# A change to a kernel

A Trainium2 kernel in raw Bass. Each change is traced through the code before it is run; then its result is given, and at the end why.

## The inputs

From the reference program:

~~~python
kernel_name = 'mk_adaln_attn_ffn_d1_seqx_r4_589c89'
~~~

The reference program's inputs, by name, type and shape:

~~~text
x: float32 [8, 512, 256]
fside_16xSxS_0: float32 [16, 512, 512]
cond_64: float32 [8, 64]
mask_BxS_bk0: bool [8, 512]
L0_cond_g_in: float32 [256]
L0_cond_null_attn_bias: float32 [16]
L0_cond_Wq: float32 [256, 1024]
L0_cond_Wkv: float32 [256, 128]
L0_cond_Wo: float32 [1024, 256]
L0_cond_g_out: float32 [256]
L0_attn_Wq: float32 [256, 256]
L0_attn_bq: float32 [256]
L0_attn_Wdown: float32 [256, 64]
L0_attn_bdown: float32 [64]
L0_attn_Wup: float32 [64, 512]
L0_attn_bup: float32 [512]
L0_attn_Wout: float32 [256, 256]
L0_attn_bout: float32 [256]
L0_cond2_wt: float32 [8, 256]
L0_cond2_wg: float32 [8, 64]
L0_cond2_w_gate: float32 [8, 256, 128]
L0_cond2_w_up: float32 [8, 256, 128]
L0_cond2_w_down: float32 [8, 128, 256]
L0_cond2_sw_gate: float32 [256, 256]
L0_cond2_sw_up: float32 [256, 256]
L0_cond2_sw_down: float32 [256, 256]
L0_ffn_in_proj_w: float32 [768, 256]
L0_ffn_in_proj_b: float32 [768]
L0_ffn_out_proj_w: float32 [256, 256]
L0_ffn_out_proj_b: float32 [256]
L0_ffn_ln1_g: float32 [256]
L0_ffn_ln1_b: float32 [256]
L0_ffn_ln2_g: float32 [256]
L0_ffn_ln2_b: float32 [256]
L0_ffn_w_group: float32 [256, 4]
L0_ffn_b_group: float32 [4]
L0_ffn_w_expert: float32 [4, 256, 2]
L0_ffn_b_expert: float32 [4, 2]
L0_ffn_w1: float32 [8, 256, 512]
L0_ffn_b1: float32 [8, 512]
L0_ffn_w2: float32 [8, 512, 256]
L0_ffn_b2: float32 [8, 256]
~~~

## The kernel

This version passes the check below. Parts that the changes do not touch are left out, as marked.

~~~python
from contextlib import ExitStack
import numpy as np
import concourse.bass as bass
from concourse import mybir
F32 = mybir.dt.float32
# ... lines 6 to 11 stand in the diff
P = 128
NB = 8
S = 512
NT = 4
D = 256
H = 16
DH = 64
NN = NB * NT
EPS = 1e-5
NEG = -1.0e30
CAUSAL = [0, 128, 384, 768, 1280]
# ... lines 23 to 36 left out
class Counts:
# ... lines 38 to 40 left out
        self.idle, self.over, self.count, self.landed = {True: [], False: []}, set(), {}, []
# ... lines 42 to 49 left out
    def did(self, name, *key):
        step = 16 if name[:2] in ("d_", "i_") else 1
        if not self.real:
            if name not in self.sem:
                self.begin(name)
            i = self.sem[name][0]
            self.count[i] += step
            assert key not in self.value[name], (name, key)
            self.value[name][key] = self.count[i]
        return self.sem[name][1], step
    def mark(self):
        self.landed.append([(name, *list(v)[-1]) for name, v in self.value.items() if name[:2] in ("d_", "i_")])
    def retire(self):
        for name in list(self.sem):
            if name not in self.over:
                self.over.add(name)
                self.idle[name[:2] == "i_"].append(self.sem[name])
# ... lines 67 to 69 left out
    def wait_ge(self, *conds):
        if not self.c.real:
            return
        want = {}
        flat = list(conds)
        while flat:
            x = flat.pop(0)
            if isinstance(x, list):
                flat = x + flat
            elif x is not None:
                i, sem = self.c.sem[x[0]]
                v = self.c.value[x[0]][x[1:]]
                if v > max(self.seen.get(i, 0), want.get(i, (0, 0))[0]):
                    want[i] = (v, sem)
        for i, (v, sem) in want.items():
            self.e.wait_ge(sem, v)
            self.seen[i] = v
class Cell:
    def __init__(self, ap, *over):
        self.ap, self.over = ap, list(over)
class Use:
    def __init__(self, i, cell):
        self.i, self.ap, self.room = i, cell.ap, cell.over
class Ring:
    def __init__(self, cells):
        self.cells = [c if isinstance(c, Cell) else Cell(c) for c in cells]
        self.n, self.taken = 0, {}
    def take(self, key, *over):
        if key not in self.taken:
            i = self.n % len(self.cells)
            self.n += 1
            self.taken[key] = Use(i, self.cells[i])
            self.cells[i].over = list(over)
        return self.taken[key]
    def of(self, key):
        return self.taken[key] if key in self.taken else Use(0, self.cells[0])
class Arena:
    def __init__(self, nc, start, end):
        self.nc, self.start, self.pos, self.end = nc, start, start, end
    def __call__(self, name, shape, dt=F32):
        size = int(np.prod(shape[1:])) * mybir.dt.size(dt)
        at = (self.pos + 31) // 32 * 32
# ... lines 112 to 123 left out
def at(name, *key):
    return (name, *key)
def merge(*streams):
    done, out = [0] * len(streams), []
# ... lines 128 to 137 left out
def weave(*streams):
    done = [0] * len(streams)
    total = max(n for _, n in streams)
    for k in range(1, total + 1):
        out = []
        for i, (g, n) in enumerate(streams):
            while done[i] < n * k // total:
                done[i] += 1
                out += next(g, [])
        yield out
    rest = [x for g, _ in streams for part in g for x in part]
    if rest:
        yield rest
def cols(t):
# ... lines 152 to 161 stand in the diff
    yield [("turn_x", b, 0)]
    yield [("turn_x", b, 1)]
    yield [("keys", b)]
    yield [("vals", b)]
def head_steps(b):
    yield [("turn_h", b, 0)]
    yield [("turn_h", b, 1)]
    yield [("lat", b)]
    def front(t):
        yield [("q2", b, t)]
        yield [("kv2", b, t)]
    def middle(t):
        for u in range(4):
            yield [("hs", b, t, u)]
        yield [("hs_soft", b, t)]
        yield [("hs_sum", b, t)]
        for u in range(4):
            yield [("hv", b, t, u)]
        yield [("hv_end", b, t)]
    def back(t):
        yield [("turn_o", b, t)]
        yield []
        yield [("x1", b, t)]
    for i in range(NT + 2):
        parts = []
        if i >= 2:
            parts.append((back(i - 2), 3))
        if i < NT:
            parts.append((front(i), 2))
        if 1 <= i <= NT:
            parts.append((middle(i - 1), 11))
# ... lines 193 to 262 stand in the diff
    k.order1, k.tail1 = order_one()
# ... lines 264 to 275 stand in the diff
    k.awq = sb("w_awq", [P, 2, D])
    k.bq = sb("w_bq", [P, D])
    k.wd = sb("w_wd", [P, 2, DH])
    k.bd = sb("w_bd", [DH, 1])
    k.wup = sb("w_wup", [DH + 1, 512])
    k.wout = sb("w_wout", [P, 2, D])
    k.bout = sb("w_bout", [P, D])
    k.tmpA = sb("prod", [P, 3072])
# ... lines 284 to 308 stand in the diff
    k.latT = sb("latT", [DH + 1, S])
    k.qs = Ring([sb(f"qs{i}", [P, D]) for i in range(3)])
    k.kvs = Ring([sb(f"kvs{i}", [P, 2, D]) for i in range(3)])
    k.sc = Ring([sb(f"sc{i}", [P, D]) for i in range(2)])
# ... lines 313 to 316 left out
    k.ob.cells[0].over = [at("nvwo_mm", 0)]
    k.ob.cells[1].over = [at("d_zx", 0), at("d_ze", 0)]
# ... lines 319 to 322 left out
        cell.over = [at("wn1", 0), at("wn1", 1)]
    for step, *key in k.order1 + k.tail1:
        if step in ("hs", "hv"):
# ... lines 326 to 330 left out
    k.rS = Ring([k.ps[:, i, :] for i in (0, 1, 2, 3)])
    k.rM = Ring([k.ps[:, i, :] for i in (4, 7)])
    k.acc = [k.ps[:, i, :] for i in (5, 6)]
def ln_tiles(sb, tag, n):
    return [dict(st=sb(f"{tag}st{i}", [P, NT, 6]), mv=sb(f"{tag}mv{i}", [P, NT, 2]),
                 ve=sb(f"{tag}ve{i}", [P, NT]), rs=sb(f"{tag}rs{i}", [P, NT])) for i in range(n)]
def sync_one(k, sp, w):
    ins, did = k.ins, k.c.did
    xv = ins["x"].rearrange("b (t p) d -> b p t d", p=P)
    wkv = ins["cond_wkv"].rearrange("(c p) n -> p c n", p=P)
    nvc = ins["cond"][1:2, :].rearrange("a d -> d a")
    def once(name, dst, src):
        sp.dma_start(dst, src).then_inc(*did("d_" + name, 0))
    once("ident", cols(k.ident), ins["c_ident"])
# ... lines 345 to 351 stand in the diff
    for j in range(2):
        sp.dma_start(k.nv[DH * j:DH * j + DH, :], nvc).then_inc(*did("d_nv", j))
    once("wo", cols(k.wo), ins["cond_wo"].rearrange("(c p) n -> p c n", p=P))
    once("gout", cols(k.gout), ins["g_out"])
    once("awq", cols(k.awq), ins["attn_wq"].rearrange("(c p) n -> p c n", p=P))
    once("bq", cols(k.bq), row(ins["attn_bq"]))
    once("wd", cols(k.wd), ins["attn_wdown"].rearrange("(c p) n -> p c n", p=P))
    once("bdn", cols(k.bd), ins["attn_bdown"].rearrange("(n o) -> n o", o=1))
    sp.dma_start(k.wup[0:DH, :], ins["attn_wup"]).then_inc(*did("d_wup", 0))
    sp.dma_start(k.wup[DH:DH + 1, :], ins["attn_bup"].rearrange("(o n) -> o n", o=1)).then_inc(*did("d_wup", 1))
    once("wout", cols(k.wout), ins["attn_wout"].rearrange("(c p) n -> p c n", p=P))
    once("bout", cols(k.bout), row(ins["attn_bout"]))
    sync_one_steps(k, sp, w, k.order1)
def sync_one_steps(k, sp, w, order):
    ins, did = k.ins, k.c.did
    xv = ins["x"].rearrange("b (t p) d -> b p t d", p=P)
    for step, *key in order:
        if step == "keys":
            b = key[0]
            if b + 1 < NB:
                w.wait_ge(at("turn_x", b, 0), at("turn_x", b, 1))
# ... lines 373 to 379 stand in the diff
            for name, d in (("d_zx", k.xsd), ("d_ze", k.xed)):
                sp.dma_start(d.rearrange("(n p) d -> p n d", p=P), z.broadcast_to([P, d.shape[0] // P, D])).then_inc(*did(name, 0))
        elif step == "turn_o":
            b, t = key
            x = k.xr.of((b, t))
            w.wait_ge(x.room)
            sp.dma_start(x.ap[:, :], ins["x"][b, t * P:(t + 1) * P, :]).then_inc(*did(f"d_xr{t % 2}", b, t))
        elif step == "x1":
            b, t = key
            w.wait_ge(at("x1", b, t))
            sp.dma_start(k.x1d[b * NT + t], k.xr.of((b, t)).ap[:, :]).then_inc(*did(f"d_x1_{t % 2}", b, t))
def tensor_one(k, pe, w, order):
    did, ident = k.c.did, k.ident
    for step, *key in order:
        if step == "turn_x":
            b, c = key
            m = k.rM.take(("turn_x", b, c), at("xnT", b, c))
            w.wait_ge(at("d_ident", 0), m.room)
            for t in range(NT):
                w.wait_ge(at("norm_x", b, t))
                i = pe.transpose(m.ap[:, t * P:(t + 1) * P], k.xin[:, t, c * P:(c + 1) * P], ident[:, :])
            i.then_inc(*did("turn_x", b, c))
        elif step == "keys":
# ... lines 403 to 411 stand in the diff
            m = k.rM.take(("vals", b), at("vcp", b), at("snl", b))
            xn = k.xnT.of(b)
            w.wait_ge(at("xnT", b, 0), at("xnT", b, 1), at("d_wv", 0), at("wnull", 0), at("wnull", 1), m.room)
            for t in range(NT):
                for c in range(2):
# ... lines 417 to 423 stand in the diff
        elif step == "fold_value":
            m = k.rM.take(("fold",), at("nvwo", 0))
            w.wait_ge(at("nvb", 15), at("d_wo", 0), m.room)
            for c in range(8):
                i = pe.matmul(m.ap[0:H, 0:D], k.nvb[:, c, :], k.wo[:, c, :], start=(c == 0), stop=(c == 7))
# ... lines 429 to 465 stand in the diff
                    pt = k.ptb.of((b, 2 * p + j))
# ... lines 467 to 476 stand in the diff
            w.wait_ge(at("oc", b, p), at("d_wo", 0))
            if p == 0 and b:
                w.wait_ge([at("norm_o", b - 1, t) for t in range(NT)])
            for t in range(NT):
                i = pe.matmul(k.acc[t // 2][:, t % 2 * D:(t % 2 + 1) * D], o.ap[:, t * P:(t + 1) * P], k.wo[:, p, :],
                              start=(p == 0 and t % 2 == 0), stop=False, skip_group_check=True)
            i.then_inc(*did("wo", b, p))
        elif step == "pn_turn":
            b = key[0]
            m = k.rM.take(("pn", b), at("pnT", b))
# ... lines 487 to 493 stand in the diff
            w.wait_ge(at("pnT", b), at("nvwo", 0))
            for j in range(2):
                i = pe.matmul(k.acc[u][:, j * D:(j + 1) * D], k.pnT[:, (2 * u + j) * P:(2 * u + j + 1) * P], k.nvwo[:, :],
                              start=False, stop=True, skip_group_check=True)
            i.then_inc(*did("null", b, u))
        elif step == "turn_h":
            b, c = key
            m = k.rM.take(("turn_h", b, c), at("hT", b, c))
            w.wait_ge([at("norm_o", b, t) for t in range(NT)], m.room)
            for t in range(NT):
                i = pe.transpose(m.ap[:, t * P:(t + 1) * P], k.hn[:, t, c * P:(c + 1) * P], ident[:, :])
# ... lines 505 to 540 left out
def vector_one(k, dv, w, order):
    did = k.c.did
    rM, rS = k.rM, k.rS
    for step, *key in order:
# ... lines 545 to 550 left out
        elif step == "fold_key":
            w.wait_ge(at("d_wq", 0), at("d_nk", 0))
            for c in range(2):
                t3 = k.tmpA[:, c * 1024:(c + 1) * 1024].rearrange("p (h d) -> p h d", h=H)
                q3 = k.wq[:, c, :].rearrange("p (h d) -> p h d", h=H)
                dv.tensor_tensor(t3, q3, k.nk[:, :].unsqueeze(1).broadcast_to([P, H, DH]), ALU.mult).then_inc(*did("wn0", c))
                w.wait_ge(at("wn0", c))
                dv.tensor_reduce(k.wnull[:, c, :], t3, AX, ALU.add).then_inc(*did("wn1", c))
                w.wait_ge(at("wn1", c))
                dv.tensor_scalar(k.wnull[:, c, :], k.wnull[:, c, :], 0.125, None, ALU.mult).then_inc(*did("wnull", c))
        elif step == "fold_value":
            dv.memset(k.nvb, 0.0).then_inc(*did("nvb0", 0))
            w.wait_ge(at("nvb0", 0), at("d_nv", 0), at("d_nv", 1))
            for c in range(8):
                for j in range(2):
                    dv.tensor_copy(k.nvb[DH * j:DH * j + DH, c, 2 * c + j:2 * c + j + 1],
                                   k.nv[DH * j:DH * j + DH, :]).then_inc(*did("nvb", 2 * c + j))
            w.wait_ge(at("nvwo_mm", 0))
# ... lines 569 to 614 stand in the diff
                w.wait_ge(at("null", b - 1, 1))
            dv.tensor_copy(k.pnT[:, :], rM.of(("pn", b)).ap[0:H, :]).then_inc(*did("pnT", b))
        elif step == "null":
            b, u = key
            w.wait_ge(at("null", b, u))
            if b:
                w.wait_ge([at("norm_o", b - 1, 2 * u + j) for j in range(2)])
            ln_stats(k, dv, w, "lno", key, k.lno[u], [k.acc[u][:, 0:D], k.acc[u][:, D:2 * D]])
        elif step == "norm_o":
# ... lines 624 to 628 left out
            for j in range(2):
                dv.tensor_scalar(k.hn[:, 2 * u + j, :], k.acc[u][:, j * D:(j + 1) * D], n["mv"][:, j, 0:1], n["rs"][:, j:j + 1],
                                 ALU.subtract, ALU.mult).then_inc(*did("norm_o", b, 2 * u + j))
        elif step == "q2":
# ... lines 633 to 635 left out
            dv.tensor_tensor(q.ap[:, :], rM.of(("q2", b, t)).ap[:, 0:D], k.bq[:, :], ALU.add).then_inc(*did("q2b", b, t))
        elif step in ("hs", "hv"):
# ... lines 638 to 642 left out
        elif step == "hs_soft":
# ... lines 644 to 650 left out
            dv.tensor_tensor(s3, s3, sm.ap[:, 0, :].unsqueeze(2).broadcast_to([P, H, H]), ALU.subtract).then_inc(*did("hs_d", b, t))
        elif step == "hs_sum":
# ... lines 653 to 655 left out
            dv.tensor_reduce(sm.ap[:, 1, :], heads(s.ap[:, :]), AX, ALU.add).then_inc(*did("hs_s", b, t))
            w.wait_ge(at("hs_s", b, t))
            dv.reciprocal(sm.ap[:, 2, :], sm.ap[:, 1, :]).then_inc(*did("hs_c", b, t))
        elif step == "hv_end":
# ... lines 660 to 663 left out
            dv.tensor_tensor(o3, o3, sm.ap[:, 2, :].unsqueeze(2).broadcast_to([P, H, 16]), ALU.mult).then_inc(*did("hv_n", b, t))
        elif step == "x1":
# ... lines 666 to 668 left out
            dv.tensor_tensor(x.ap[:, :], rM.of(("x1", b, t)).ap[:, 0:D], x.ap[:, :], ALU.add).then_inc(*did("x1", b, t))
def ln_stats(k, dv, w, tag, key, n, srcs):
    did = k.c.did
# ... lines 672 to 677 left out
    dv.tensor_scalar(n["ve"][:, 0:len(srcs)], n["mv"][:, 0:len(srcs), 1], EPS, None, ALU.add).then_inc(*did(tag + "_ve", *key))
# ... lines 679 to 682 left out
def product(k, e, w, step, b, t, u):
# ... lines 684 to 694 left out
    e.tensor_tensor(out, one, two, ALU.mult).then_inc(*k.c.did(*product_done(step, b, t, u)))
def product_sum(k, dv, w, step, b, t, u):
# ... lines 697 to 704 left out
    dv.tensor_reduce(heads(dst.ap[:, :])[:, 4 * u:4 * u + 4, :], src, AX, ALU.add).then_inc(*k.c.did(step + "_r", b, t, u))
# ... lines 706 to 711 left out
def scalar_one(k, ac, w, order):
    did = k.c.did
    rM, rS = k.rM, k.rS
    for step, *key in order:
        if step == "turn_x":
            b, c = key
            xn = k.xnT.take(b, at("kmm", b), at("vmm", b), at("qmm", b, 7))
            w.wait_ge(at("turn_x", b, c), at("d_gin", 0), xn.room)
            ac.activation(xn.ap[:, c, :], rM.of(("turn_x", b, c)).ap, ACT.Identity, scale=k.gin[:, c:c + 1]).then_inc(*did("xnT", b, c))
        elif step == "norm_x":
            b, n = key[0], k.lnx[0]
            w.wait_ge(at("lnx_nm", b))
            for t in range(NT):
                ac.activation(k.xin[:, t, :], k.xin[:, t, :], ACT.Identity, bias=k.nmr[:, t:t + 1],
# ... lines 726 to 767 stand in the diff
            i = ac.activation(pt.ap[:, KEYCOL[kt]:KEYCOL[kt] + n], m.ap[:, 0:n], ACT.Copy)
            if lot == 1:
                i = ac.activation(pt.ap[:, KEYCOL[3]:KEYCOL[4]], m.ap[:, n:n + P], ACT.Copy)
            i.then_inc(*did("ptc", b, h, lot))
        elif step == "turn_h":
# ... lines 773 to 776 left out
            ac.activation(k.hT[:, c, :], rM.of(("turn_h", b, c)).ap, ACT.Identity, scale=k.gout[:, c:c + 1]).then_inc(*did("hT", b, c))
        elif step == "lat":
# ... lines 779 to 782 left out
            ac.activation(k.latT[0:DH, :], rM.of(("lat", b)).ap[0:DH, :], ACT.Identity, bias=k.bd[:, :]).then_inc(*did("latT", b))
        elif step == "kv2":
# ... lines 785 to 788 left out
            ac.activation(heads(kv.ap[:, 0, :]), m4[:, :, 0, :], ACT.Copy).then_inc(*did("kv2c", b, t, 0))
            ac.activation(kv.ap[:, 1, :].rearrange("p (d g) -> p g d", g=H), m4[:, :, 1, :], ACT.Copy).then_inc(*did("kv2c", b, t, 1))
        elif step == "hs_soft":
# ... lines 792 to 794 left out
            ac.activation(s.ap[:, :], s.ap[:, :], ACT.Exp, scale=0.25).then_inc(*did("hs_e", b, t))
        elif step == "turn_o":
# ... lines 797 to 799 left out
            ac.activation(ot.ap[:, :, :], rM.of(("turn_o", b, t)).ap[:, 0:D].rearrange("p (c k) -> p c k", c=2),
                          ACT.Copy).then_inc(*did("oT", b, t))
def gpsimd_one(k, po, w, order):
    did = k.c.did
    for step, *key in order:
        if step == "causal":
            g = key[0]
            w.wait_ge(at(f"d_bias{g}", NT - 1))
            for t in range(NT):
                d = k.bias[:, 2 * g:2 * g + 2, CAUSAL[t] + P * t:CAUSAL[t + 1]]
                po.affine_select(out=d, in_=d, compare_op=ALU.is_ge, fill=NEG, base=0, pattern=[[0, 2], [-1, P]],
                                 channel_multiplier=1).then_inc(*did("causal", g, t))
        elif step == "ln_x":
            n = k.lnx[0]
            w.wait_ge(at("lnx_ve", *key), at("mhalf", 0))
            po.tensor_tensor(n["rs"][:, 0:NT], n["ve"][:, 0:NT], k.mhalf[:, 0:NT], ALU.pow).then_inc(*did("lnx_rs", *key))
            w.wait_ge(at("minus", 0))
            po.tensor_tensor(k.nmr[:, :], n["mv"][:, :, 0], k.minus[:, :], ALU.mult).then_inc(*did("lnx_ne", *key))
            w.wait_ge(at("lnx_rs", *key), at("lnx_ne", *key))
            po.tensor_tensor(k.nmr[:, :], k.nmr[:, :], n["rs"][:, 0:NT], ALU.mult).then_inc(*did("lnx_nm", *key))
        elif step == "null":
            n = k.lno[key[1]]
            w.wait_ge(at("lno_ve", *key), at("mhalf", 0))
            po.tensor_tensor(n["rs"][:, 0:2], n["ve"][:, 0:2], k.mhalf[:, 0:2], ALU.pow).then_inc(*did("lno_rs", *key))
        elif step == "clear":
            po.memset(k.obs[1][:, :], 0.0).then_inc(*did("zero", 0))
        elif step in ("hs", "hv"):
# ... lines 827 to 829 left out
        elif step == "turn_o":
# ... lines 831 to 833 left out
            po.tensor_tensor(x.ap[:, :], x.ap[:, :], k.bout[:, :], ALU.add).then_inc(*did("xb", b, t))
# ... lines 835 to 867 left out
    sb, low = Arena(nc, k.split, k.hi), Arena(nc, k.base + 17 * 1024, k.split)
# ... lines 869 to 875 left out
    k.before = sb("ew_before", [P, E8, E8])
# ... lines 877 to 925 left out
    did = k.c.did
# ... lines 927 to 952 left out
def tensor_two(k, pe, w, order):
    did, ident = k.c.did, k.ident
# ... lines 955 to 1064 left out
    did, z = k.c.did, k.slots[tag]
# ... lines 1066 to 1093 left out
    did, z, ns = k.c.did, k.slots[tag], n + 7
# ... lines 1095 to 1114 left out
    did = k.c.did
# ... lines 1116 to 1122 left out
        elif step in ("r_soft", "r_rank", "r_cnt", "r_oh"):
# ... lines 1124 to 1177 left out
    did = k.c.did
# ... lines 1179 to 1215 left out
    did, ins = k.c.did, k.ins
# ... lines 1217 to 1330 left out
        for kt in range(NT + 1):
# ... lines 1332 to 1370 left out
def setup_three(k, nc, ins):
    sb = Arena(nc, k.end2, k.hi)
# ... lines 1373 to 1380 left out
    k.part = Ring(parts)
    k.part.cells[0].over = [at(f"d_kone{i}", 3) for i in range(8)]
# ... lines 1383 to 1389 left out
        k.va.cells[i].over = [at("m_va1", i)]
    k.mmx = Ring([sb(f"m_mx{i}", [P, NT, H]) for i in range(2)])
    k.mhl = sb("m_mhl", [4, 2, S], F32R)
    k.pt = Ring([sb(f"m_pt{i}", [P, G4, S]) for i in range(2)])
    k.of = sb("m_of", [P, S])
    k.rc = sb("m_rc", [P, NT, G4])
# ... lines 1396 to 1401 left out
    half = 4 * G4 * S * 4
# ... lines 1403 to 1410 left out
    did = k.c.did
# ... lines 1412 to 1461 left out
def tensor_three(k, pe, w, order):
    did, ident = k.c.did, k.ident
    for step, *key in order:
# ... lines 1465 to 1501 left out
        elif step == "m_st":
            b, g, kt, j = key
# ... lines 1504 to 1507 left out
        elif step == "m_av":
            b, g, kt = key
# ... lines 1510 to 1540 left out
    did = k.c.did
# ... lines 1542 to 1610 left out
def scalar_three(k, ac, w, order):
    did, ins = k.c.did, k.ins
    for step, *key in order:
# ... lines 1614 to 1630 left out
        elif step == "m_st":
            b, g, kt, j = key
# ... lines 1633 to 1653 left out
    did = k.c.did
# ... lines 1655 to 1683 left out
            po.tensor_tensor(n["rs"][:, 0:1], n["ve"][:, 0:1], k.mhalf[:, 0:1], ALU.pow).then_inc(*did("lnm_rs", b, t))
# ... lines 1685 to 1710 left out
    sb = Spaces(*k.spare)
# ... lines 1712 to 1745 left out
    did = k.c.did
# ... lines 1747 to 1775 left out
def tensor_four(k, pe, w, order):
    did, ident = k.c.did, k.ident
# ... lines 1778 to 1848 left out
    did = k.c.did
# ... lines 1850 to 1893 left out
                dv.scalar_tensor_tensor(k.hxr[:, z, :], k.x2[:, z, :], n["rs"][:, i:i + 1], k.hxr[:, z, :],
                                        ALU.mult, ALU.add).then_inc(*did("h_res", b, i))
def gating(k, dv, w, g):
    did = k.c.did
# ... lines 1898 to 1912 left out
    dv.tensor_tensor(xl, xl, qwide(1), ALU.subtract).then_inc(*did("hg_sub", g))
    w.wait_ge(at("hg_exp", g))
    dv.tensor_reduce(col(2), gl, AX, ALU.add)
    dv.tensor_reduce(quad(3), xl, AX, ALU.add).then_inc(*did("hg_add", g))
    w.wait_ge(at("hg_add", g))
    dv.reciprocal(col(4), col(2))
    dv.reciprocal(quad(5), quad(3)).then_inc(*did("hg_rec", g))
    w.wait_ge(at("hg_rec", g))
    dv.tensor_tensor(gl, gl, wide(4), ALU.mult)
    dv.tensor_tensor(xl, xl, qwide(5), ALU.mult).then_inc(*did("hg_p", g))
# ... lines 1923 to 1929 left out
    for i in range(G):
        dv.tensor_tensor(s_[:, 9:13, :, i].rearrange("p j t -> p t j"), quad(7),
                         k.hbefore[:, i, 0:G].unsqueeze(1).broadcast_to([P, n, G]), ALU.mult).then_inc(*did("hg_cnt", g, i))
    for i in range(G):
        w.wait_ge(at("hg_cnt", g, i))
        dv.tensor_reduce(s_[:, 8, :, i], s_[:, 9:13, :, i].rearrange("p j t -> p t j"), AX, ALU.add).then_inc(*did("hg_num", g, i))
# ... lines 1936 to 1938 left out
    dv.tensor_tensor(quad(7), quad(7), quad(8), ALU.mult).then_inc(*did("hg_w", g, 1))
    w.wait_ge(at("hg_w", g, 1))
    dv.tensor_tensor(quad(7), quad(7), wide(6), ALU.mult).then_inc(*did("hg_w", g, 2))
    dv.tensor_tensor(quad(3), xl[:, :, :, 0], xl[:, :, :, 1], ALU.is_ge).then_inc(*did("hg_ge", g))
    w.wait_ge(at("hg_w", g, 2), at("hg_topx", g))
    dv.tensor_tensor(quad(7), quad(7), quad(1), ALU.mult).then_inc(*did("hg_w", g, 3))
    w.wait_ge(at("hg_w", g, 3), at("hg_ge", g))
    dv.tensor_tensor(pairs[:, :, :, 0], quad(7), quad(3), ALU.mult).then_inc(*did("hg_w", g, 4))
    w.wait_ge(at("hg_w", g, 4))
    dv.tensor_tensor(pairs[:, :, :, 1], quad(7), pairs[:, :, :, 0], ALU.subtract).then_inc(*did("hg_out", g))
def scalar_four(k, ac, w, order):
    did, ins = k.c.did, k.ins
    def load(name, i, dst, src):
        ac.dma_start(dst, src).then_inc(*did("d_" + name, i))
    for step, *key in order:
# ... lines 1954 to 1967 left out
        elif step == "h_turn":
            b = key[0]
            xt = k.hxT.take(b, at("h_lg", b))
            for c in range(2):
                w.wait_ge(at("h_tr", b, c), xt.room)
                ac.activation(xt.ap[:, c, :], k.hA.of(("turn", b, c)).ap, ACT.Copy).then_inc(*did("h_xT", b, c))
        elif step == "h_score":
# ... lines 1975 to 1977 left out
            ac.activation(l.ap[:, :], k.hH.of(("score", b)).ap[0:12, :], ACT.Identity, bias=k.bgx[:, 0:1]).then_inc(*did("h_lgT", b))
        elif step == "h_gate":
# ... lines 1980 to 1982 left out
            ac.activation(l, l, ACT.Exp).then_inc(*did("hg_exp", g))
        elif step == "h_expert":
            j = key[0]
            if j < NS_H:
                t = k.hsT.take(j, at("h_h", j))
                w.wait_ge(at("h_sT_t", j), t.room)
                ac.activation(t.ap[:, :, :], k.hA.of(("e", j)).ap[:, 0:D].rearrange("p (c k) -> p c k", c=2), ACT.Copy).then_inc(*did("h_sT", j))
# ... lines 1990 to 1994 left out
        elif step == "h_collect":
# ... lines 1996 to 1998 left out
            ac.activation(g.ap[:, :], k.ident[:, :], ACT.Copy, scale=k.gsum[:, n:n + 1]).then_inc(*did("h_dg", n))
def gpsimd_four(k, po, w, order):
    did = k.c.did
    for step, *key in order:
# ... lines 2003 to 2012 left out
        elif step == "h_norm":
# ... lines 2014 to 2016 left out
            po.tensor_tensor(n["rs"][:, 0:NT], n["ve"][:, 0:NT], k.mhalf[:, 0:NT], ALU.pow).then_inc(*did("lnh_rs", b))
# ... lines 2018 to 2020 left out
        self.nc, self.ins, self.out = nc, ins, out
# ... lines 2022 to 2029 left out
        sb = Arena(nc, self.lo, self.hi)
        self.ident = sb("ident", [P, P])
# ... lines 2032 to 2043 left out
def row(v):
# ... lines 2045 to 2057 left out
def tensor_program(k, pe, w, part):
# ... lines 2059 to 2063 left out
    elif part == 2:
        tensor_two(k, pe, w, k.order2)
    elif part == 3:
        tensor_three(k, pe, w, k.order3)
    else:
# ... lines 2069 to 2080 stand in the diff
        for x in k.tail:
            (vector_one if x[0] in ONE else vector_two)(k, dv, w, [x])
    elif part == 2:
        vector_two(k, dv, w, k.order2)
    elif part == 3:
# ... lines 2086 to 2125 left out
        for part in range(PARTS):
# ... lines 2127 to 2148 left out
    before = np.tril(np.ones((8, 8), np.float32), -1)
# ... lines 2150 to 2187 left out
    ins = {k: nc.dram_tensor("in_" + k, v.shape, mybir.dt.from_np(v.dtype), kind="ExternalInput").ap()
           for k, v in arrays.items()}
# ... lines 2190 to 2193 left out
~~~

## The check

Each version is built for the chip and then run in the instruction-level simulator with its race detector on. The run must end, and the outputs must be finite and agree with the reference within bounds. A version can fail by a data race, a semaphore race, a deadlock, NaN or inf, wrong values, a read of memory that it has not written, or a refusal by the build. The simulator fills memory that was never written with NaN and refuses most reads of bytes that still belong to an earlier tile.

## Change 1, to the kernel above

~~~diff
--- before.py
+++ after.py
@@ -6,6 +6,7 @@
 F32R = mybir.dt.float32r
 I32 = mybir.dt.int32
 U8 = mybir.dt.uint8
+BF16 = mybir.dt.bfloat16
 ALU = mybir.AluOpType
 ACT = mybir.ActivationFunctionType
 AX = mybir.AxisListType.X
@@ -152,10 +153,12 @@
     return t[tuple(slice(None) for _ in t.shape)]
 def heads(ap, d=16):
     return ap.rearrange("p (h d) -> p h d", d=d)
-SEG = [1156, 898, 514, 0]
-ALL = [(1155, 1284), (898, 1155), (513, 898), (0, 513)]
-def nulls(row):
-    return row.rearrange("p (a b) -> p a b", a=2)[:, :, 512:514]
+SEG = [0, 130, 386, 772]
+ALL = [(0, 129), (129, 386), (386, 771), (771, 1284)]
+def nulls(rows):
+    return rows.rearrange("p j (a b) -> p j a b", a=2)[:, :, :, 128:130]
+def of_pair(ap, p):
+    return ap[:, :, 2 * p:2 * p + 2].rearrange("p (a b) j -> p j a b", a=2)
 def pre_steps(b):
     yield [("ln_x", b)]
     yield [("norm_x", b)]
@@ -193,70 +196,50 @@
         yield from weave(*parts)
 def order_one():
     out = [("ln_x", 0), ("norm_x", 0), ("fold_key",), ("turn_x", 0, 0), ("turn_x", 0, 1), ("keys", 0), ("vals", 0),
-           ("fold_value",), ("queries", 0, 0), ("queries", 0, 1)]
-    last = NB * H
-    def unit(n):
-        return n // H, n % H
-    def score(n):
-        if n < last:
-            for t in range(NT):
-                yield [("score", *unit(n), t)] + ([("soft", *unit(n))] if t == NT - 1 else [])
-    def turn(n):
-        if 0 <= n < last:
-            for lot in range(3):
-                yield [("turn_p", *unit(n), lot)]
-    def step(n):
-        sc, pt = score(n), turn(n - 3)
-        x = []
-        if n < H // 2:
-            x.append(("causal", n))
-        x += next(sc, [])
-        if n % 2 == 1 and n >= 5 and n - 4 < last:
-            b, h = unit(n - 4)
-            x.append(("values", b, h // 2))
-        yield x
-        yield next(sc, []) + next(pt, [])
-        x = []
-        if n % 2 == 0 and n + 4 < last:
-            b, h = unit(n + 4)
-            x.append(("queries", b, h // 2))
-        yield x
-        x = []
-        if 1 <= n <= last:
-            x.append(("normal", *unit(n - 1)))
-        yield x + next(sc, []) + next(pt, [])
-        x = next(sc, [])
-        if n % 2 == 0 and n >= 6 and n - 5 < last:
-            b, h = unit(n - 5)
-            x.append(("project", b, h // 2))
-            if h == H - 1:
-                yield x + [("pn_turn", b)]
-                yield [("null", b, 0)]
-                yield [("null", b, 1)]
-                yield [("norm_o", b, 0)]
-                yield [("norm_o", b, 1)]
-                x = []
-        yield x
-        yield [y for part in sc for y in part] + [y for part in pt for y in part]
+           ("fold_value",), ("queries", 0, 0)]
+    half = H // 2
+    last = NB * half
+    def step(m):
+        new, old, done = m < last, 1 <= m <= last, 2 <= m <= last + 1
+        n, o, d = [(x // half, x % half) for x in (m, m - 1, m - 2)]
+        score = lambda t: [("score", *n, t)] if new else []
+        soft = lambda t: [("soft", *n, t)] if new else []
+        turn = lambda *lots: [("turn_p", o[0], 2 * o[1] + j, lot) for j, lot in lots] if old else []
+        yield ([("causal", m)] if m < half else []) + score(0)
+        yield turn((0, 0), (0, 1)) + ([("nulls", *n)] if new else []) + soft(0)
+        x = ([("normal", *o)] if old else []) + ([("divide", *d)] if done else [])
+        yield x + ([("queries", (m + 1) // half, (m + 1) % half)] if m + 1 < last else [])
+        yield score(1)
+        yield turn((0, 2), (1, 0)) + soft(1) + ([("spread", *o)] if old else [])
+        x = [("project", *d)] if done else []
+        end = done and d[1] == half - 1
+        yield x + ([("pn_turn", d[0])] if end else [])
+        yield score(2)
+        yield turn((1, 1), (1, 2)) + soft(2) + ([("null", d[0], 0)] if end else [])
+        yield [("null", d[0], 1), ("norm_o", d[0], 0)] if end else []
+        yield score(3) + ([("norm_o", d[0], 1)] if end else [])
+        yield []
+        yield ([("values", *o)] if old else []) + soft(3)
     side, hd = [], None
-    for n in range(last + 6):
-        if n == H:
+    for m in range(last + 2):
+        if m == half:
             out.append(("clear",))
-        if n % H == 1 and n // H + 1 < NB:
-            side.append([pre_steps(n // H + 1), 0.18, 0.0])
-        if n >= H + 5 and (n - 5) % H == 0:
+        if m % half == 1 and m // half + 1 < NB:
+            side.append([pre_steps(m // half + 1), 0.18, 0.0])
+        if m >= half + 2 and (m - 2) % half == 0:
             if hd:
                 out += [y for part in hd[0] for y in part]
-            hd = [head_steps((n - 5) // H - 1), 0.5, 0.0]
+            hd = [head_steps((m - 2) // half - 1), 0.5, 0.0]
             side.append(hd)
-        for x in step(n):
+        for x in step(m):
             out += x
             for s in side:
                 s[2] += s[1]
                 while s[2] >= 1.0:
                     s[2] -= 1.0
                     out += next(s[0], [])
-    return out, [y for part in hd[0] for y in part]
+    out += [y for part in hd[0] for y in part]
+    return out, [y for part in head_steps(NB - 1) for y in part]
 def setup_one(k, nc, ins):
     k.split = (k.hi - 160000) // 32 * 32
     sb, top = Arena(nc, k.base, k.split), Arena(nc, k.split, k.hi)
@@ -264,12 +247,14 @@
     k.xin = sb("xin", [P, NT, D])
     k.gin = sb("w_gin", [P, 2])
     k.wq = top("w_wq", [P, 2, 1024])
-    k.wk = sb("w_wk", [P, 2, DH])
+    k.wk = sb("w_wk", [P, 2, 2, DH])
     k.wv = sb("w_wv", [P, 2, DH])
     k.nk = sb("w_nk", [P, DH])
     k.nb = sb("w_nb", [P, NT, H])
     k.nv = sb("w_nv", [P, 1])
-    k.mrow = Ring([sb(f"mrow{i}", [DH + 1, S], U8) for i in range(2)])
+    k.mrow = Ring([sb(f"mrow{i}", [P, S], U8) for i in range(2)])
+    k.mneg = Ring([sb(f"mneg{i}", [P, S], BF16) for i in range(2)])
+    k.mone1 = sb("mone1", [P, P], BF16)
     k.bias = top("bias", [P, H, 1280])
     k.wo = top("w_wo", [P, 8, D])
     k.gout = sb("w_gout", [P, 2])
@@ -284,25 +269,18 @@
     k.wnull = sb("wnull", [P, 2, H])
     k.nvwo = sb("nvwo", [H, D])
     k.xnT = Ring([top(f"xnT{i}", [P, 2, S]) for i in range(2)])
-    q6 = [top(f"qT{i}", [P, S]) for i in range(6)]
-    k.q6 = q6
-    k.qT = Ring(q6)
-    for i in range(6):
-        k.qT.cells[i].over = [at("qones", i)]
+    k.qT = Ring([top(f"qT{i}", [P, S]) for i in range(2)])
     k.oTT = Ring([top(f"oTT{i}", [P, S]) for i in range(2)])
-    k.kz2 = [top(f"kz{i}", [P, S]) for i in range(2)]
-    k.kz = Ring(k.kz2)
-    for i in range(2):
-        k.kz.cells[i].over = [at("kzeros", i)]
+    k.kz = Ring([top(f"kz{i}", [P, S]) for i in range(2)])
     k.vt = Ring([top(f"vt{i}", [P, NT, DH]) for i in range(2)])
     k.snl = Ring([sb(f"snl{i}", [P, NT, H]) for i in range(2)])
-    k.pb = Ring([top(f"pb{i}", [P, 1284]) for i in range(4)])
+    k.pb = Ring([top(f"pb{i}", [P, 2, 1284]) for i in range(2)])
     k.ptb = Ring([top(f"ptb{i}", [P, 1280]) for i in range(2)])
     k.mst = Ring([sb(f"mst{i}", [P, 2, 2, NT]) for i in range(4)])
-    k.rcb = Ring([sb(f"rcb{i}", [P, NT, H]) for i in range(2)])
-    k.rcw = Ring([sb("rcw", [P, NT, P])])
-    k.rsb = Ring([sb("rsb", [P, S])])
-    k.pnn = Ring([sb(f"pnn{i}", [P, NT, H]) for i in range(2)])
+    k.rcb = Ring([sb(f"rcb{i}", [P, H, NT]) for i in range(2)])
+    k.rsb = Ring([top(f"rsb{i}", [P, S]) for i in range(3)])
+    k.rdd = nc.dram_tensor("rd_scratch", [2, H, NT, P], F32).ap()
+    k.pnn = Ring([sb(f"pnn{i}", [P, H, NT]) for i in range(2)])
     k.pnT = sb("pnT", [H, S])
     k.hn = sb("hn", [P, NT, D])
     k.hT = sb("hT", [P, 2, S])
@@ -345,7 +323,8 @@
     sp.dma_start(cols(k.xin), xv[0]).then_inc(*did("d_xin", 0))
     once("gin", cols(k.gin), ins["g_in"])
     once("wq", cols(k.wq), ins["cond_wq"].rearrange("(c p) n -> p c n", p=P))
-    once("wk", cols(k.wk), wkv[:, :, 0:DH])
+    for j in range(2):
+        sp.dma_start(k.wk[:, :, j, :], wkv[:, :, 0:DH]).then_inc(*did("d_wk", j))
     once("wv", cols(k.wv), wkv[:, :, DH:2 * DH])
     once("nk", cols(k.nk), ins["cond"][0:1, :].broadcast_to([P, DH]))
     once("nb", cols(k.nb), ins["null_bias"].rearrange("(o n h) -> o n h", o=1, n=1).broadcast_to([P, NT, H]))
@@ -373,7 +352,22 @@
                 sp.dma_start(cols(k.xin), xv[b + 1]).then_inc(*did("d_xin", b + 1))
             m8 = k.mrow.of(b)
             w.wait_ge(m8.room)
-            sp.dma_start(m8.ap[DH:DH + 1, :], ins["mask"][b:b + 1, :].bitcast(U8)).then_inc(*did(f"d_mrow{b % 2}", b))
+            sp.dma_start(m8.ap[:, :], ins["mask"][b:b + 1, :].bitcast(U8).broadcast_to([P, S])).then_inc(*did(f"d_mrow{b % 2}", b))
+        elif step == "normal":
+            b, p = key
+            w.wait_ge(at("rden", b, p))
+            if b > 1:
+                w.wait_ge(at(f"d_rsb{k.rsb.of((b - 2, p)).i}", b - 2, p, 1))
+            sp.dma_start(k.rdd[b % 2, 2 * p:2 * p + 2].rearrange("j t q -> q (j t)"), k.rcb.of(b).ap[:, 2 * p:2 * p + 2, :].rearrange("q j t -> q (j t)"),
+                         allow_slow_non_contiguous=True).then_inc(*did(f"d_rd{p % 2}", b, p))
+        elif step == "spread":
+            b, p = key
+            r = k.rsb.take((b, p), at("oc", b, p))
+            w.wait_ge(at(f"d_rd{p % 2}", b, p), r.room)
+            for j in range(2):
+                sp.dma_start(r.ap[DH * j:DH * j + DH, :],
+                             k.rdd[b % 2, 2 * p + j:2 * p + j + 1].rearrange("j t q -> j (t q)").broadcast_to([DH, S])
+                             ).then_inc(*did(f"d_rsb{r.i}", b, p, j))
         elif step == "clear":
             z = k.obs[1][:, :].unsqueeze(1)
             w.wait_ge(at("zero", 0))
@@ -403,9 +397,9 @@
             b = key[0]
             m = k.rM.take(("keys", b), at("kcp", b))
             xn = k.xnT.of(b)
-            w.wait_ge(at("xnT", b, 0), at("xnT", b, 1), at("d_wk", 0), m.room)
+            w.wait_ge(at("xnT", b, 0), at("xnT", b, 1), at("d_wk", 1), m.room)
             for c in range(2):
-                i = pe.matmul(m.ap[0:DH, :], k.wk[:, c, :], xn.ap[:, c, :], start=(c == 0), stop=(c == 1))
+                i = pe.matmul(m.ap, k.wk[:, c, :, :], xn.ap[:, c, :], start=(c == 0), stop=(c == 1))
             i.then_inc(*did("kmm", b))
         elif step == "vals":
             b = key[0]
@@ -417,7 +411,7 @@
                     pe.matmul(m.ap[:, t * DH:(t + 1) * DH], xn.ap[:, c, t * P:(t + 1) * P], k.wv[:, c, :],
                               start=(c == 0), stop=(c == 1))
                 for c in range(2):
-                    r = 256 + (NT - 1 - t) * H
+                    r = 256 + t * H
                     i = pe.matmul(m.ap[:, r:r + H], xn.ap[:, c, t * P:(t + 1) * P], k.wnull[:, c, :],
                                   start=(c == 0), stop=(c == 1))
             i.then_inc(*did("vmm", b))
@@ -429,37 +423,40 @@
             i.then_inc(*did("nvwo_mm", 0))
         elif step == "queries":
             b, p = key
-            m = k.rM.take(("queries", b, p), at("qcp_v", b, 2 * p), at("qcp_a", b, 2 * p + 1))
+            m = k.rM.take(("queries", b, p), at("qcp", b, p))
             xn = k.xnT.of(b)
             w.wait_ge(at("xnT", b, 0), at("xnT", b, 1), at("d_wq", 0), m.room)
             for c in range(2):
                 i = pe.matmul(m.ap, k.wq[:, c, p * P:(p + 1) * P], xn.ap[:, c, :], start=(c == 0), stop=(c == 1))
             i.then_inc(*did("qmm", b, p))
+            k.qT.take((b, p), at("S", b, p, NT - 1, 1))
+        elif step == "score":
+            b, p, t = key
+            n = P * (t + 1)
+            ms = [k.rS.take(("S", b, p, t, j), at("ttr", b, p, t, j)) for j in range(2)]
+            k.pb.take((b, p), at("T", b, 2 * p + 1, 2), at("pnn", b, p))
+            q, kz, mn = k.qT.of((b, p)), k.kz.of(b), k.mneg.of(b)
+            w.wait_ge(at("qcp", b, p), at("kcp", b), at("maskm", b), at("mone1", 1), [m.room for m in ms])
             for j in range(2):
-                k.qT.take((b, 2 * p + j), at("S", b, 2 * p + j, NT - 1))
-        elif step == "score":
-            b, h, t = key
-            n = P * (t + 1)
-            m = k.rS.take(("S", b, h, t), at("ttr", b, h, t))
-            k.pb.take((b, h), at("T", b, h, 2), at("pnn", b, h))
-            q, kz = k.qT.of((b, h)), k.kz.of(b)
-            w.wait_ge(at("qcp_a" if h % 2 else "qcp_v", b, h), at("kcp", b), at("maskm", b), m.room)
-            pe.matmul(m.ap[:, 0:n], q.ap[:, t * P:(t + 1) * P], kz.ap[:, 0:n], start=True, stop=True).then_inc(*did("S", b, h, t))
+                pe.matmul(ms[j].ap[:, 0:n], k.mone1[DH * j:DH * j + DH, :], mn.ap[DH * j:DH * j + DH, 0:n],
+                          start=True, stop=False, tile_position=(DH * j, 0))
+            for j in range(2):
+                pe.matmul(ms[j].ap[:, 0:n], q.ap[DH * j:DH * j + DH, t * P:(t + 1) * P], kz.ap[DH * j:DH * j + DH, 0:n],
+                          start=False, stop=True, tile_position=(DH * j, 0)).then_inc(*did("S", b, p, t, j))
         elif step == "turn_p":
             b, h, lot = key
-            pb = k.pb.of((b, h))
+            pb = k.pb.of((b, h // 2)).ap[:, h % 2, :]
             m = k.rS.take(("T", b, h, lot), at("ptc", b, h, lot))
             if lot == 0:
                 k.ptb.take((b, h), at("O", b, h // 2))
             w.wait_ge(m.room)
             for j, (kt, t) in enumerate(LOTS[lot]):
-                w.wait_ge(at("exp", b, h, t))
-                i = pe.transpose(m.ap[:, j * P:(j + 1) * P], pb.ap[:, SEG[t] + kt * P:SEG[t] + (kt + 1) * P], ident[:, :])
+                w.wait_ge(at("exp", b, h // 2, t, h % 2))
+                i = pe.transpose(m.ap[:, j * P:(j + 1) * P], pb[:, SEG[t] + kt * P:SEG[t] + (kt + 1) * P], ident[:, :])
             i.then_inc(*did("T", b, h, lot))
         elif step == "values":
             b, p = key
-            m, r = k.rM.take(("values", b, p), at("oc", b, p)), k.rS.take(("R", b, p), at("rsb", b, p))
-            v = k.vt.of(b)
+            m, v = k.rM.take(("values", b, p), at("oc", b, p)), k.vt.of(b)
             w.wait_ge(at("vcp", b), [at("ptc", b, 2 * p + j, lot) for j in range(2) for lot in range(3)], m.room)
             for kt in range(NT):
                 for j in range(2):
@@ -467,10 +464,6 @@
                     i = pe.matmul(m.ap[DH * j:DH * j + DH, kt * P:S], v.ap[:, kt, :], pt.ap[:, KEYCOL[kt]:KEYCOL[kt + 1]],
                                   start=(kt == 0), stop=(kt == NT - 1), tile_position=(0, DH * j))
             i.then_inc(*did("O", b, p))
-            w.wait_ge(at("rcw", b, p), r.room)
-            for t in range(NT):
-                i = pe.transpose(r.ap[:, t * P:(t + 1) * P], k.rcw.of((b, p)).ap[:, NT - 1 - t, :], ident[:, :])
-            i.then_inc(*did("R", b, p))
         elif step == "project":
             b, p = key
             o = k.oTT.of((b, p))
@@ -487,7 +480,7 @@
             pn = k.pnn.of(b)
             w.wait_ge(at("pnr", b), m.room)
             for t in range(NT):
-                i = pe.transpose(m.ap[0:H, t * P:(t + 1) * P], pn.ap[:, NT - 1 - t, :], ident[:, :])
+                i = pe.transpose(m.ap[0:H, t * P:(t + 1) * P], pn.ap[:, :, t], ident[:, :])
             i.then_inc(*did("pnT_t", b))
         elif step == "null":
             b, u = key
@@ -569,46 +562,44 @@
             dv.tensor_copy(k.nvwo[:, :], rM.of(("fold",)).ap[0:H, 0:D]).then_inc(*did("nvwo", 0))
         elif step == "keys":
             b = key[0]
-            kz, m8 = k.kz.take(b, at("S", b, H - 1, NT - 1)), k.mrow.take(b, at("maskm", b))
-            w.wait_ge(at(f"d_mrow{b % 2}", b), kz.room)
-            dv.tensor_scalar(kz.ap[DH:DH + 1, :], m8.ap[DH:DH + 1, :], 1.0, -NEG, ALU.subtract, ALU.mult).then_inc(*did("maskm", b))
+            mn, m8 = k.mneg.take(b, at("S", b, H // 2 - 1, NT - 1, 1)), k.mrow.take(b, at("maskm", b))
+            w.wait_ge(at(f"d_mrow{b % 2}", b), mn.room)
+            dv.tensor_scalar(mn.ap[:, :], m8.ap[:, :], 1.0, -NEG, ALU.subtract, ALU.mult).then_inc(*did("maskm", b))
         elif step == "vals":
             b = key[0]
             m = rM.of(("vals", b))
-            v, sn = k.vt.take(b, at("O", b, 7)), k.snl.take(b, at("nulls", b, H - 1))
+            v, sn = k.vt.take(b, at("O", b, 7)), k.snl.take(b, at("nulls", b, H // 2 - 1))
             w.wait_ge(at("vmm", b), v.room)
             dv.tensor_copy(v.ap[:, :, :], m.ap[:, 0:256]).then_inc(*did("vcp", b))
             w.wait_ge(at("d_nb", 0), sn.room)
             dv.scalar_tensor_tensor(sn.ap[:, :, :], m.ap[:, 256:256 + NT * H], -1.0, k.nb[:, :, :], ALU.mult, ALU.subtract).then_inc(*did("snl", b))
-        elif step == "queries":
+        elif step == "score":
+            b, p, t = key
+            n = P * (t + 1)
+            pb = k.pb.of((b, p))
+            ms = k.mst.take((b, p), at("rden", b, p))
+            sn = k.snl.of(b)
+            w.wait_ge([at("causal", p, i) for i in range(NT)], at("snl", b), pb.room, ms.room)
+            for j in range(2):
+                h = 2 * p + j
+                w.wait_ge(at("S", b, p, t, j))
+                dv.tensor_tensor_reduce(pb.ap[:, j, SEG[t]:SEG[t] + n], rS.of(("S", b, p, t, j)).ap[:, 0:n],
+                                        k.bias[:, h, CAUSAL[t]:CAUSAL[t + 1]], -1.0, sn.ap[:, t, h:h + 1], ALU.add, ALU.min,
+                                        ms.ap[:, 0, j, t:t + 1]).then_inc(*did("ttr", b, p, t, j))
+        elif step == "normal":
             b, p = key
-            q = k.qT.of((b, 2 * p))
-            w.wait_ge(at("qmm", b, p), q.room)
-            dv.tensor_scalar(q.ap[0:DH, :], rM.of(("queries", b, p)).ap[0:DH, :], 0.125, None, ALU.mult).then_inc(*did("qcp_v", b, 2 * p))
-        elif step == "score":
-            b, h, t = key
-            n = P * (t + 1)
-            pb = k.pb.of((b, h))
-            ms = k.mst.take((b, h // 2), [at("rden", b, h // 2 * 2 + j) for j in range(2)])
-            sn = k.snl.of(b)
-            w.wait_ge(at("S", b, h, t), [at("causal", h // 2, i) for i in range(NT)], at("snl", b), pb.room, ms.room)
-            dv.tensor_tensor_reduce(pb.ap[:, SEG[t]:SEG[t] + n], rS.of(("S", b, h, t)).ap[:, 0:n],
-                                    k.bias[:, h, CAUSAL[t]:CAUSAL[t + 1]], -1.0, sn.ap[:, NT - 1 - t, h:h + 1], ALU.add, ALU.min,
-                                    ms.ap[:, 0, h % 2, t:t + 1]).then_inc(*did("ttr", b, h, t))
-        elif step == "normal":
-            b, h = key
-            rc = k.rcb.take(b, at("pnr", b), at("rcw", b, 7))
-            w.wait_ge(at("exp", b, h, NT - 1), rc.room)
-            dv.reciprocal(rc.ap[:, :, h], k.mst.of((b, h // 2)).ap[:, 1, h % 2, :]).then_inc(*did("rden", b, h))
-        elif step == "values":
+            rc = k.rcb.take(b, at("pnr", b), [at(f"d_rd{i}", b, 6 + i) for i in range(2)])
+            w.wait_ge(at("exp", b, p, NT - 1, 1), rc.room)
+            dv.reciprocal(rc.ap[:, 2 * p:2 * p + 2, :], k.mst.of((b, p)).ap[:, 1, :, :]).then_inc(*did("rden", b, p))
+        elif step == "divide":
             b, p = key
-            o = k.oTT.take((b, p), at("wo", b, p))
-            w.wait_ge(at("O", b, p), at("rsb", b, p), o.room)
-            dv.tensor_tensor(o.ap[:, :], rM.of(("values", b, p)).ap, k.rsb.of((b, p)).ap[:, :], ALU.mult).then_inc(*did("oc", b, p))
+            o, r = k.oTT.take((b, p), at("wo", b, p)), k.rsb.of((b, p))
+            w.wait_ge(at("O", b, p), at(f"d_rsb{r.i}", b, p, 1), o.room)
+            dv.tensor_tensor(o.ap[:, :], rM.of(("values", b, p)).ap, r.ap[:, :], ALU.mult).then_inc(*did("oc", b, p))
         elif step == "pn_turn":
             b = key[0]
             pn = k.pnn.of(b)
-            w.wait_ge(at("pnn", b, H - 1), at("rden", b, H - 1))
+            w.wait_ge(at("pnn", b, H // 2 - 1), at("rden", b, H // 2 - 1))
             dv.tensor_tensor(pn.ap[:, :, :], pn.ap[:, :, :], k.rcb.of(b).ap[:, :, :], ALU.mult).then_inc(*did("pnr", b))
             w.wait_ge(at("pnT_t", b))
             if b:
@@ -726,42 +717,34 @@
                               scale=n["rs"][:, t:t + 1]).then_inc(*did("norm_x", b, t))
         elif step == "keys":
             b = key[0]
-            kz = k.kz.of(b)
+            kz = k.kz.take(b, at("S", b, H // 2 - 1, NT - 1, 1))
             w.wait_ge(at("kmm", b), kz.room)
-            ac.activation(kz.ap[0:DH, :], rM.of(("keys", b)).ap[0:DH, :], ACT.Copy).then_inc(*did("kcp", b))
+            ac.activation(kz.ap[:, :], rM.of(("keys", b)).ap, ACT.Copy).then_inc(*did("kcp", b))
         elif step == "queries":
             b, p = key
-            q = k.qT.of((b, 2 * p + 1))
+            q = k.qT.of((b, p))
             w.wait_ge(at("qmm", b, p), q.room)
-            ac.activation(q.ap[0:DH, :], rM.of(("queries", b, p)).ap[DH:P, :], ACT.Copy, scale=0.125).then_inc(*did("qcp_a", b, 2 * p + 1))
+            ac.activation(q.ap[:, :], rM.of(("queries", b, p)).ap, ACT.Copy, scale=0.125).then_inc(*did("qcp", b, p))
+        elif step == "nulls":
+            b, p = key
+            pb, sn = k.pb.of((b, p)), k.snl.of(b)
+            w.wait_ge(at("snl", b), pb.room)
+            ac.activation(nulls(pb.ap), of_pair(sn.ap, p), ACT.Copy).then_inc(*did("nulls", b, p))
         elif step == "soft":
-            b, h = key
-            pb, sn = k.pb.of((b, h)), k.snl.of(b)
-            pn = k.pnn.take(b, at("pnT_t", b))
-            nm, rs = [k.mst.of((b, h // 2)).ap[:, i, h % 2, :] for i in range(2)]
-            w.wait_ge(at("snl", b), pb.room)
-            ac.activation(nulls(pb.ap), sn.ap[:, :, h].rearrange("p (a b) -> p a b", a=2), ACT.Copy).then_inc(*did("nulls", b, h))
-            w.wait_ge(at("nulls", b, h))
-            for t in range(NT):
-                part = pb.ap[:, ALL[t][0]:ALL[t][1]]
-                w.wait_ge(at("ttr", b, h, t))
-                ac.activation(part, part, ACT.Exp, bias=nm[:, t:t + 1], scale=-1.0,
-                              accum_out=rs[:, NT - 1 - t:NT - t]).then_inc(*did("exp", b, h, t))
-            w.wait_ge(at("exp", b, h, NT - 1), pn.room)
-            ac.activation(pn.ap[:, :, h].rearrange("p (a b) -> p a b", a=2), nulls(pb.ap), ACT.Copy).then_inc(*did("pnn", b, h))
-        elif step == "values":
-            b, p = key
-            r = k.rsb.take((b, p), at("oc", b, p))
-            w.wait_ge(at("R", b, p), r.room)
-            ac.activation(r.ap[:, :], rS.of(("R", b, p)).ap, ACT.Copy).then_inc(*did("rsb", b, p))
+            b, p, t = key
+            pb, ms = k.pb.of((b, p)), k.mst.of((b, p)).ap
+            w.wait_ge(at("nulls", b, p))
+            for j in range(2):
+                part = pb.ap[:, j, ALL[t][0]:ALL[t][1]]
+                w.wait_ge(at("ttr", b, p, t, j))
+                ac.activation(part, part, ACT.Exp, bias=ms[:, 0, j, t:t + 1], scale=-1.0,
+                              accum_out=ms[:, 1, j, t:t + 1]).then_inc(*did("exp", b, p, t, j))
+            if t == NT - 1:
+                pn = k.pnn.take(b, at("pnT_t", b))
+                w.wait_ge(at("exp", b, p, NT - 1, 1), pn.room)
+                ac.activation(pn.ap[:, 2 * p:2 * p + 2, :].rearrange("p j (a b) -> p j a b", a=2), nulls(pb.ap), ACT.Copy).then_inc(*did("pnn", b, p))
         elif step == "turn_p":
             b, h, lot = key
-            if h % 2 and lot == 0:
-                p = h // 2
-                r = k.rcw.take((b, p), at("R", b, p))
-                w.wait_ge(at("rden", b, 2 * p), at("rden", b, 2 * p + 1), r.room)
-                ac.activation(r.ap[:, :, :].rearrange("p t (i d) -> p t i d", i=2),
-                              k.rcb.of(b).ap[:, :, 2 * p:2 * p + 2].unsqueeze(3).broadcast_to([P, NT, 2, DH]), ACT.Copy).then_inc(*did("rcw", b, p))
             m, pt = rS.of(("T", b, h, lot)), k.ptb.of((b, h))
             w.wait_ge(at("T", b, h, lot), pt.room)
             kt, n = LOTS[lot][0][0], [4, 3, 2][lot] * P
@@ -2069,12 +2052,10 @@
         tensor_four(k, pe, w, k.order4)
 def vector_program(k, dv, w, part):
     if part == 0:
-        for i, q in enumerate(k.q6):
-            dv.memset(q[DH:P, :], 0.0).then_inc(*k.c.did("qzeros", i))
-            w.wait_ge(at("qzeros", i))
-            dv.memset(q[DH:DH + 1, :], 1.0).then_inc(*k.c.did("qones", i))
-        for i, z in enumerate(k.kz2):
-            dv.memset(z[DH:P, :], 0.0).then_inc(*k.c.did("kzeros", i))
+        dv.memset(k.mone1[:, :], 0.0).then_inc(*k.c.did("mone0", 0))
+        w.wait_ge(at("mone0", 0))
+        for j in range(2):
+            dv.memset(k.mone1[DH * j:DH * j + 1, :], 1.0).then_inc(*k.c.did("mone1", j))
         dv.memset(k.latT[DH:DH + 1, :], 1.0).then_inc(*k.c.did("latones", 0))
         vector_one(k, dv, w, k.order1)
     elif part == 1:
~~~

### Trace

1. The diff, hunk by hunk.
   - Adds the `BF16` name.
   - New `SEG`, `ALL` and `nulls`, plus `of_pair`: the column layout of `pb`.
   - `order_one` now works on head pairs, with steps `nulls`, `divide` and `spread`; the head-step flush stays.
   - `wk` doubled; `mrow` on 128 partitions; new `mneg` and `mone1`.
   - `qT` 6 to 2 slots; `pb` 2 pair slots; `rcw` gone; `rsb` 3 slots; DRAM `rdd`.
   - Sync: two `d_wk` DMAs, a broadcast mask, and the reciprocal's round trip on `d_rd*` and `d_rsb*`.
   - PE: `keys`, `vals`, `queries`, row-tiled `score`, `turn_p`, `values` without the R transposes, `pn_turn`.
   - Vector: mask, pair `ttr`, `normal`, `divide`. Scalar: `kcp`, `qcp`, `nulls`, split `soft`.
   - Memsets of q and kz replaced by ones for `mone1`.

2. Layout. SEG/ALL give t=0: scores 0..127, null 128; t=1: null 129, scores 130..385; t=2: scores 386..769, null 770; t=3: null 771, scores 772..1283. `nulls` splits 1284 into 2 x 642 and takes 128:130, so 128, 129, 770, 771. `of_pair` gives t = 0,1 then 2,3, in the same order. `vals` now stores at `256 + t * H`, and `ttr` reads `sn.ap[:, t, h:h + 1]`. The indices agree.

3. Mask. Are all contracted rows written? `mneg` is written on 128 partitions by `maskm`. `mone1` is zeroed, then rows 0 and 64 are set to 1 after `at("mone0", 0)`. Each 64-row matmul therefore adds one mask row: 0 or about -1e30. PE waits for `maskm` and `at("mone1", 1)`. kz and qT are copied on all 128 partitions, so the dropped memsets leave no unwritten byte.

4. Do the two row tiles collide in PSUM? The Trainium skill (PSUM page) says different row tiles must not write one bank at the same time. `ms` is two successive takes of `rS`, whose four cells are four banks, so j=0 and j=1 have different banks. Each bank gets one `start=True` matmul and then its accumulation.

5. DMA round trip. `rden` covers both heads of a pair. `d_rd{p%2}`: `spread` of (b,p) waits for it on the sync queue before `normal` of (b,p+2) issues, so one increment is in flight per semaphore. `d_rsb{r.i}`: two DMAs, and the reader waits for key j=1, the full sum. The ring of 3 is reused only after `oc`. The rewrite of `rdd[b % 2]` waits for the `d_rsb` of b-2. `d_wk` likewise is awaited at 32, both copies. These are ordered.

6. The `values` bank. `m = k.rM.take(("values", b, p), at("oc", b, p))` holds one of the two `rM` banks (4, 7) until `oc`. `oc` used to be issued by the vector in the `values` step itself; now it belongs to `("divide", *d)`, d = m-2. `values` of pair n is the 12th yield of step n+1; `divide` of n is in the third yield of step n+2. Question: can two further `rM` takes fall between them in the list? The second would land in the held bank and PE would wait for `oc`.

7. Side streams in that window. Every `step(m)` yields 12 times. The pre stream at 0.18 emits at its yields 6, 12, 17, 23, 28, 34, starting at m=1 mod 8. Its `rM` users are turn_x at yields 5 and 11 of the second step, and keys and vals at yields 4 and 10 of the third. None is in the window after yields 12, 1 and 2. `queries` follows `divide` in its list. The head stream at 0.5 emits after yields 2, 4, ..., 12, six parts a step.

8. Count of the head stream. Parts 1 to 3: two turn_h and lat. i=0: `front(0)` alone, 2 parts (4, 5). i=1: 11 parts (6 to 16). i=2: 17 to 27. i=3: 28 to 38. i=4: `back(2)` with `middle(3)`, 39 to 49. i=5: `back(3)`, 50 to 52. The first head stream (b=0) starts at m=10 and gets 8 steps x 6 = 48 parts by the last yield of m=17. At m=18, `(m - 2) % half == 0` and `hd` exists, so `out += [y for part in hd[0] for y in part]` places parts 49 to 52 before step 18.

9. Contents of the flush. Part 48 is k=10 of i=4: 3*10//11 = 2, so nothing new from `back(2)`. Part 49 is k=11: 33//11 = 3, so `("x1", 0, 2)` and then `("hv_end", 0, 3)`. Parts 50 to 52: `("turn_o", 0, 3)`, nothing, `("x1", 0, 3)`. Step 17 ended with `values` of pair 16, key (2, 0). After it the only side items are part 48 and the pre stream's `norm_x`, neither taking `rM`.

10. Run on PE. `values` (2,0) takes bank X of `rM`. `x1` (0,2) takes the other, since the ring alternates by `self.n % len(self.cells)`. `turn_o` (0,3) takes X; `take` captures the cell's `over`, which is `oc` (2,0). The PE code for turn_o and x1 is left out, but the consumers print `rM.of(("turn_o", b, t))` and `rM.of(("x1", b, t))`, so both live in `rM`. Entering X before `oc` would overwrite values not yet read, so the room wait has to hold PE there.

11. Run on the vector engine. It walks the same list in order: `x1` (0,2), `hv_end` (0,3), `x1` (0,3), then step 18: `score` t=0, `normal` of pair 17, and `divide` of pair 16. Could it reach `divide` first? No: `x1` (0,3) reads the bank that PE's x1 matmul fills, and that matmul stands after turn_o (0,3) in PE's list. The Trainium skill describes the vector queue as strict FIFO, so `divide` cannot pass it.

12. The cycle: turn_o (0,3) on PE waits for `oc` (2,0); `oc` (2,0) stands behind `x1` (0,3) on the vector; that waits for PE's x1 (0,3), which stands behind turn_o (0,3). No DMA or scalar work breaks it; `oc`'s other inputs (O, `d_rsb`, `wo`) do not matter.

13. Other places. `rS`: each score pair waits only for `ttr` or `ptc` earlier in the list. The `mst`, `rcb` and `pnn` rooms name their last readers. SBUF shrinks: qT loses four 2 KiB slots and `rcw` goes, against small additions.

14. Weighing. The data layout, mask and DMA chain close. The circular wait at the flush before step 18 follows from list order and not timing, so it is met on every schedule. The forecast is a deadlock between PE and the vector engine over an `rM` bank.

Verdict before the run: it deadlocks (chance of passing: 5 in 100).

### Result

The version deadlocked.

~~~text
DeadlockException: Deadlock detected!
simulate(): machine quiescent with 9 timeline(s) still parked — deadlock:
  Core 0: SP is stuck at I-28752 (DMACopy, kernel.py:384): s49 (Sem150) is 3 and must be >= 4. PE I-9052 (Matmult, kernel.py:1514) would add 1, but comes 4501 instructions after I-1687, where PE is stuck; 73 more instructions would add to it.
  Core 0: DVE is stuck at I-14954 (EventSemaphore, just before kernel.py:660): s16 (Sem117) is 3 and must be >= 4. ACT I-26257 (DMACopy, kernel.py:1935) would add 16, but comes 2363 instructions after I-22182, where ACT is stuck; 30 more instructions would add to it.
  Core 0: PE is stuck at I-1687 (Matmult, kernel.py:524): s34 (Sem135) is 16 and must be >= 17. DVE I-14967 (TensorTensor, kernel.py:598) would add 1, but comes 9 instructions after I-14954, where DVE is stuck; 57 more instructions would add to it.
  Core 0: ACT is stuck at I-22182 (EventSemaphore, just before kernel.py:783): s15 (Sem116) is 3 and must be >= 4. PE I-1688 (Matmult, kernel.py:524) would add 1, but comes 1 instruction after I-1687, where PE is stuck; 32 more instructions would add to it.
  Core 0: PL is stuck at I-26849 (EventSemaphore, just before kernel.py:686): s41 (Sem142) is 4 and must be >= 5. PE I-8388 (Matmult, kernel.py:1453) would add 1, but comes 4081 instructions after I-1687, where PE is stuck; 44 more instructions would add to it.
~~~

## Trying a fix

Step 12, with the count in steps 8 and 9, found it. PE's s34, 16 short of 17, is `oc` (2,0) at line 598; DVE, by line 660, wants the fourth `x1` matmul. A repair can place the flush outside the span from `values` to `divide`.

~~~diff
--- before.py
+++ after.py
@@ -228,9 +228,9 @@
             side.append([pre_steps(m // half + 1), 0.18, 0.0])
         if m >= half + 2 and (m - 2) % half == 0:
-            if hd:
-                out += [y for part in hd[0] for y in part]
             hd = [head_steps((m - 2) // half - 1), 0.5, 0.0]
             side.append(hd)
-        for x in step(m):
+        for i, x in enumerate(step(m)):
+            if i == 11 and hd and m % half == 1:
+                out += [y for part in hd[0] for y in part]
             out += x
             for s in side:
~~~

At m=17 the flush of parts 48 to 52 now precedes the twelfth yield, so `values` (2,0) has not taken its bank and `oc` (1,7) is already listed. The other windows of the 0.5 stream hold at most one `rM` take: parts 31 and 42. The same placement serves every later batch. The risk is a value error or race in later batches that the deadlock hid; steps 2 to 5 make that the smaller chance. Chance of passing: 80 in 100.

The patched version passed the check.

The pass confirms the placement: parts 48 to 52 precede `values`, no wait is added and no step of the change is dropped, so the patch cures the fault (not run on a chip). Given up is only the later place of those parts, now ahead of `soft(3)`. The flush after the loop is empty and could go. That DVE wants the fourth `x1` matmul rests on a left-out wait, so it is likely. The list of parts 31 and 42 above is one short: part 1, the `turn_h` after the second yield of the stream's first step, also takes an `rM` bank before `divide`; the bound of one take per window still holds.

## Why change 1 failed

The rule is the code's own: `take` hands on `over`, and every engine walks one list. A slot's release may therefore stand, in that list, behind the next take of the same slot only if nothing that the release must wait for, or that its engine must finish first, depends on that take or on what its engine does after it. The flush stood in the passing kernel too; there the vector issued `oc` in the `values` step itself, so no flush could come between. A chip would hang too (not run): the PSUM page gives a strict-FIFO vector queue and in-order matmuls.

The trace in hindsight. The forecast of a deadlock was right. Steps 8 to 12 decided it and recount correctly. Step 7 cleared only the pre stream in the ordinary window, and step 8 did not test the head stream there. Its parts 6j and 6j+1 never hold two `rM` takes (part 1 holds one `turn_h`, 31 and 42 one `turn_o` each), and the patched version, which leaves those windows alone, passed. Step 10 inferred the `rM` takes of `turn_o` and `x1` from their printed readers, as the PE lines are left out; PE parked behind `oc` bears it out.

To carry over. When a reschedule moves the step that frees a ring slot away from the step that takes it, list every take on that ring that side streams and their end-of-stream flush can put between the two, and compare with the slot count.
